# A change to a kernel

A Trainium2 kernel in raw Bass. Each change is traced through the code before it is run; then its result is given, and at the end why.

## The inputs

From the reference program:

~~~python
kernel_name = 'mk_adj_preln_d4_adj_256_60f615'
~~~

The reference program's inputs, by name, type and shape:

~~~text
x: float32 [3327, 256]
adj: float32 [3327, 3327]
L0_gnn_neigh_W: float32 [256, 256]
L0_gnn_lin_W: float32 [256, 512]
L1_gnn_W_proj: float32 [256, 256]
L1_gnn_b_proj: float32 [256]
L1_gnn_W_gcn: float32 [256, 256]
L1_gnn_b_gcn: float32 [256]
L2_gnn_W1: float32 [256, 32]
L2_gnn_W2: float32 [32, 256, 256]
L2_gnn_b: float32 [32, 256]
L3_gnn_W1: float32 [256, 256]
L3_gnn_b1: float32 [256]
L3_gnn_W2: float32 [256, 256]
L3_gnn_b2: float32 [256]
L3_gnn_W3: float32 [256, 256]
L3_gnn_b3: float32 [256]
L3_gnn_g1: float32 [256]
L3_gnn_be1: float32 [256]
L3_gnn_g2: float32 [256]
L3_gnn_be2: float32 [256]
L3_gnn_g3: float32 [256]
L3_gnn_be3: float32 [256]
~~~

## The kernel

This version passes the check below. Parts that the changes do not touch are left out, as marked.

~~~python
from contextlib import ExitStack
import concourse.bass as bass
from concourse import mybir
F32 = mybir.dt.float32
F32R = mybir.dt.float32r
BF16 = mybir.dt.bfloat16
I32 = mybir.dt.int32
ALU = mybir.AluOpType
ACT = mybir.ActivationFunctionType
AX = mybir.AxisListType
P = 128
N = 3327
T = (N + P - 1) // P
NP = T * P
F = 256
C = F // P
HB = T // 2
# ... lines 18 to 23 left out
LAYER0, LAYER1, LAYER2, LAYER3A, LAYER3B, LAYER3C = range(6)
# ... lines 25 to 29 left out
class Tile:
# ... lines 31 to 35 left out
    def prev(self):
        return Tile(self.u, 0) if self.s == 1 else Tile(self.u - 1, 1)
    def before(self, t):
        return not isinstance(self.t, int) or self.t < t
LAST = Tile(T // 2 - 1, 1)
# ... lines 41 to 51 left out
def beyond(value):
    return not isinstance(value, int) or value > 0
def column(buf, t):
    return buf[:, t:t + 1] if isinstance(t, int) else buf[:, bass.ds(t, 1)]
def build(nc, x, adjn, adjb, adjf, neigh_w, lin_wt, w_proj, b_proj, w_gcn, b_gcn, e_w1, e_w2, e_b, w1, b1, w2, b2, w3, b3,
          g1, be1, g2, be2, g3, be3, out):
    with ExitStack() as ctx:
        def sb(name, shape, dt=F32):
            return ctx.enter_context(nc.sbuf_tensor(name, shape, dt))
        def sem(name):
            return ctx.enter_context(nc.semaphore(name))
# ... lines 63 to 69 left out
        R = sb("R", [P, T, F])
        ring_at = r_at + T * F * 4
        half = HB * P
# ... lines 73 to 82 left out
        EHI, ELO = ([at(f"E{part}{s}", [P, C, 2 * F], F32R, hi_at + 8 * F * C * (2 + 2 * s + i)) for s in range(2)]
                    for i, part in enumerate(("HI", "LO")))
# ... lines 85 to 89 left out
        W = sb("W", [P, C, 2 * F])
# ... lines 91 to 93 left out
        WLO = sb("WLO", [P, C, 2 * F], F32R)
# ... lines 95 to 100 left out
        WHI = sb("WHI", [P, C, 2 * F], F32R)
        WONE = sb("WONE", [P, C, F])
        WONE_CUT = (WHI[:, 0, :].rearrange("p (a f) -> p a f", a=C), WHI[:, 1, :].rearrange("p (a f) -> p a f", a=C))
# ... lines 104 to 121 left out
        ROW = sb("ROW", [P, F])
# ... lines 123 to 127 left out
        IDN = sb("IDN", [P, P])
# ... lines 129 to 132 left out
        DINV = sb("DINV", [P, T])
# ... lines 134 to 158 left out
        x_in = [sem("x_in0"), sem("x_in1")]
        const_in, w0_in, par_in = sem("const_in"), sem("w0_in"), sem("par_in")
        nb_set, pool_set, ones_set, ident_set = sem("nb_set"), sem("pool_set"), sem("ones_set"), sem("ident_set")
        wc_done, wc_kept, w_hi, w_lo = sem("wc_done"), sem("wc_kept"), sem("w_hi"), sem("w_lo")
        st0_done, mv0_done, ve0_done, nm0_done, rstd0_done, nmr0_done = (
            sem("st0_done"), sem("mv0_done"), sem("ve0_done"), sem("nm0_done"), sem("rstd0_done"), sem("nmr0_done"))
        row0_ready, rt0_done, hthi0, htlo0, dense0_done, h0_hi, h0_lo, x0_added = (
            sem("row0_ready"), sem("rt0_done"), sem("hthi0"), sem("htlo0"), sem("dense0_done"), sem("h0_hi"),
            sem("h0_lo"), sem("x0_added"))
        raw_in = [sem(f"raw_in{i}") for i in range(4)]
        hi_ready, lo_ready, hi_used, lo_used = sem("hi_ready"), sem("lo_ready"), sem("hi_used"), sem("lo_used")
        nz_ready, nz_used = sem("nz_ready"), sem("nz_used")
        sq_ready, th_ready = sem("sq_ready"), sem("th_ready")
        cross_ready, sum_ready, sum2_ready, y_ready = (
            sem("cross_ready"), sem("sum_ready"), sem("sum2_ready"), sem("y_ready"))
        deg_kept, deg1_kept, rdeg_kept, cnt_kept = sem("deg_kept"), sem("deg1_kept"), sem("rdeg_kept"), sem("cnt_kept")
        st_done, mv_done, ve_done, rstd_done, nm_done, nmr_done = (
            sem("st_done"), sem("mv_done"), sem("ve_done"), sem("rstd_done"), sem("nm_done"), sem("nmr_done"))
        z_ready, zg_ready = sem("z_ready"), sem("zg_ready")
        row_ready, row_kept = sem("row_ready"), sem("row_kept")
        rt_done, hthi_ready, htlo_ready = sem("rt_done"), sem("hthi_ready"), sem("htlo_ready")
        ht_kept, crossb_ready = sem("ht_kept"), sem("crossb_ready")
        cmax_done, call_done, flag_done, bits_set = sem("cmax_done"), sem("call_done"), sem("flag_done"), sem("bits_set")
        frow_in, fsq_done, fval_done, fbit_done, fkeep_done, fturned, fout_ready, fout_done, frow_again = (
            sem("frow_in"), sem("fsq_done"), sem("fval_done"), sem("fbit_done"), sem("fkeep_done"), sem("fturned"),
            sem("fout_ready"), sem("fout_done"), sem("frow_again"))
        proj_done, tanh_done, h2hi_ready, h2lo_ready = (
            sem("proj_done"), sem("tanh_done"), sem("h2hi_ready"), sem("h2lo_ready"))
        dense_done, dense_kept = sem("dense_done"), sem("dense_kept")
        nst_ready, nt_done, ntt_ready = sem("nst_ready"), sem("nt_done"), sem("ntt_ready")
        dinv_pad, dinv_done = sem("dinv_pad"), sem("dinv_done")
        split_hi, split_lo, split_lo_pool = sem("split_hi"), sem("split_lo"), sem("split_lo_pool")
        ew_in = [sem("ew_in0"), sem("ew_in1")]
        ehi_ready, elo_ready = sem("ehi_ready"), sem("elo_ready")
        ein_done, ein_added = sem("ein_done"), sem("ein_added")
        out_ready, out_done = sem("out_ready"), sem("out_done")
        block = ctx.enter_context(nc.Block())
        def past(p, phases):
            return T * len([q for q in phases if q < p])
        ALL = range(6)
# ... lines 199 to 204 stand in the diff
                return RAW[:, q, :]
            return RAWX[:, q, :] if p <= LAYER1 else (RAWY, RAWZ)[q][:, :]
        def raw_landed(p, k):
            return 16 * (T // 2 * p + k.u + 1)
        def main_of(p, s):
            return pacc[s][:, 0:F]
        def cross_of(p, s):
            return pcross[s][:, 0:F] if p == LAYER0 else pacc[s][:, F:2 * F]
        def hi_of(j):
            return H[:, j, 0:F]
        def lo_of(j):
            return H[:, j, F + ONE:HC]
# ... lines 217 to 223 stand in the diff
        def weight(w, k=None):
            return WONE[:, :, :] if k is None else W[:, :, k * F:(k + 1) * F], w.rearrange("(a p) f -> p a f", p=P)
        def spread(buf, v):
            return buf[:, :], v.rearrange("(a f) -> a f", a=1).to_broadcast([P, F])
        loads_of = {
            LAYER0: [weight(w_proj, 0), weight(w_gcn, 1)],
            LAYER1: [spread(BIAS, b_gcn)],
            LAYER2: [weight(w1), spread(BIAS, b1)],
# ... lines 232 to 235 left out
        def par_count(p):
            return 16 * sum(len(loads_of[q]) for q in range(p + 1))
        @block.sync
        def _(sp):
# ... lines 240 to 245 left out
            def load_all(p, source, first=0):
                with sp.Fori(first, T // 2) as u:
# ... lines 248 to 266 left out
            with sp.If(flag):
                sp.wait_ge(lo_used, PRIME + 2 * T)
# ... lines 269 to 282 left out
            sp.wait_ge(lo_ready, RAW_PRIME + 2 * T * LAYER2 - 1)
            sp.wait_ge(hi_used, PRIME + 2 * T * LAYER2 - 1)
            sp.dma_start(EW[:, 0, :, :], e_w2[0]).then_inc(ew_in[0], 16)
            sp.wait_ge(lo_ready, RAW_PRIME + 2 * T * LAYER2)
            sp.wait_ge(hi_used, PRIME + 2 * T * LAYER2)
# ... lines 288 to 292 left out
            sp.wait_ge(dense_done, T * LAYER2)
            for p in (LAYER2, LAYER3A, LAYER3B, LAYER3C):
                load_all(p, adjb)
        @block.gpsimd
        def _(pool):
# ... lines 298 to 312 left out
            def norm0(k):
                pool.wait_ge(mv0_done, k.t + 1)
                nc.gpsimd.tensor_tensor(column(VE, k.t), MV0[:, k.s, 1:2], EPSC[:, :], ALU.add).then_inc(ve0_done, 1)
                nc.gpsimd.tensor_tensor(column(NM0, k.t), MV0[:, k.s, 0:1], MINUS[:, :], ALU.mult).then_inc(nm0_done, 1)
                pool.wait_ge(ve0_done, k.t + 1)
                nc.gpsimd.tensor_tensor(column(RSTD, k.t), column(VE, k.t), HALF[:, 0:1], ALU.pow).then_inc(rstd0_done, 1)
                pool.wait_ge(rstd0_done, k.t + 1)
                pool.wait_ge(nm0_done, k.t + 1)
                nc.gpsimd.tensor_tensor(column(NMR, k.t), column(NM0, k.t), column(RSTD, k.t), ALU.mult).then_inc(
                    nmr0_done, 1)
            tiles(pool, norm0, TAIL, 2)
# ... lines 324 to 334 stand in the diff
                    if p == LAYER1 and isinstance(k.t, int) and k.t == 1:
                        pool.wait_ge(deg_kept, T)
                        pool.wait_ge(ident_set, 4)
                        nc.gpsimd.tensor_tensor(DEG[:, :], DEG[:, :], PAD[:, :], ALU.add).then_inc(dinv_pad, 1)
                        pool.wait_ge(dinv_pad, 1)
                        nc.gpsimd.tensor_tensor(DINV[:, :], DEG[:, :], HALF[:, :], ALU.pow).then_inc(dinv_done, 1)
                    if p == LAYER1:
                        pool.wait_ge(par_in, par_count(p))
# ... lines 343 to 347 left out
                    if beyond(n):
# ... lines 349 to 351 left out
                    nc.gpsimd.tensor_tensor(NM[:, :], MV[:, 0:1], MINUS[:, :], ALU.mult).then_inc(nm_done, 1)
                    pool.wait_ge(nm_done, n + 1)
                    nc.gpsimd.tensor_tensor(NMR[:, 0:1], NM[:, :], RSTD[:, 0:1], ALU.mult).then_inc(nmr_done, 1)
# ... lines 355 to 360 left out
        def _(act):
            act.sem_inc(lo_ready, RAW_PRIME)
            act.sem_inc(hi_used, PRIME)
            act.sem_inc(lo_used, PRIME)
# ... lines 365 to 373 left out
            def hi(p, k, q):
                n = 2 * T * p + 2 * k.t + q
                if p == LAYER1:
                    act.wait_ge(th_ready, 2 * k.t + q + 1)
                else:
                    act.wait_ge(raw_in[2 * k.s + q], raw_landed(p, k))
                act.wait_ge(hi_used, n + 1)
                act.wait_ge(lo_ready, n + 3)
                nc.scalar.activation(HI[:, q, :], raw_of(p, k, q), ACT.Copy).then_inc(hi_ready, 1)
            def cross(p, k):
                n = T * p + k.t
                act.wait_ge(lo_used, PRIME + 2 * (n + 1))
                if beyond(n):
                    act.wait_ge(sum_ready, n)
                nc.scalar.activation(CROSS[:, :], cross_of(p, k.s), ACT.Copy).then_inc(cross_ready, 1)
            def row(p, k):
                n = T * p + k.t
                if p < LAYER3A:
                    act.wait_ge(nmr_done, n + 1)
                    if beyond(n):
# ... lines 394 to 396 left out
                elif p < LAYER3C:
                    act.wait_ge(row_ready, n + 1)
                    nc.scalar.activation(R[:, k.t, :], ROW[:, :], ACT.Copy).then_inc(row_kept, 1)
            def turned(p, k):
# ... lines 401 to 404 left out
                if beyond(n):
                    act.wait_ge(dense_done, n)
                if p == LAYER1 and beyond(k.t):
                    act.wait_ge(ht_kept, k.t)
                nc.scalar.activation(HTHI[:, :], pt[:, 0:F], ACT.Copy).then_inc(hthi_ready, 1)
            def dense_1(p, k):
                n = T * p + k.t
                if p == LAYER0:
# ... lines 413 to 417 left out
                    if beyond(k.t):
# ... lines 419 to 426 left out
            def dense_2(p, k):
                if p == LAYER0:
                    act.wait_ge(dense_done, k.t + 1)
                    nc.scalar.activation(HN[:, k.t, :], pd[:, F:2 * F], ACT.Copy).then_inc(dense_kept, 1)
            def cut_h(p, j):
                act.wait_ge(lo_used, PRIME + 2 * T * p - (j < HB))
                src = cut_source(p)
                if p == LAYER2:
                    act.wait_ge(ein_added, EIN_PRIME + 2 * T * (E_GROUPS - 1) + min(2 * j + 3, 2 * T))
                    act.wait_ge(ein_done, EIN_PRIME + T * (E_GROUPS - 1) + j + 1)
                else:
                    act.wait_ge(dense_kept, T * (p - 1) + j + 1)
                if p in L3:
                    nc.scalar.activation(hi_of(j), src[:, j, :], ACT.Copy, scale=DINV[:, j:j + 1]).then_inc(split_hi, 1)
                else:
                    nc.scalar.activation(hi_of(j), src[:, j, :], ACT.Copy).then_inc(split_hi, 1)
            def cut_some(p, j0, j1):
                for j in range(j0, j1):
                    cut_h(p, j)
            def params(p):
# ... lines 447 to 453 left out
                for dst, src in loads_of[p]:
                    act.dma_start(dst, src).then_inc(par_in, 16)
            def weights_hi(p):
                if p not in (LAYER1, LAYER3C):
                    act.wait_ge(par_in, par_count(p))
                    whole, high = (W, WHI) if p == LAYER0 else (WONE, WONE_CUT[0])
                    nc.scalar.activation(high[:, :, :], whole[:, :, :], ACT.Copy).then_inc(w_hi, 1)
# ... lines 461 to 466 left out
            def row0(k):
                act.wait_ge(nmr0_done, k.t + 1)
                if beyond(k.t - 1):
# ... lines 470 to 472 left out
            def turned0(k):
                act.wait_ge(rt0_done, k.t + 1)
                if beyond(k.t - 1):
                    act.wait_ge(dense0_done, k.t - 1)
                nc.scalar.activation(hthi[k.s][:, :], prow[k.s][:, 0:F], ACT.Copy).then_inc(hthi0, 1)
            def keep0(k):
                act.wait_ge(dense0_done, k.t + 1)
                nc.scalar.activation(hi_of(k.t), pden[k.s][:, 0:F], ACT.Copy).then_inc(h0_hi, 1)
            def step0(k):
                if k.before(T - 1):
                    turned0(k.next())
                if beyond(k.t):
                    keep0(k.prev())
                if k.before(T - 3):
                    row0(k.next().next().next())
            first = Tile(0, 0)
            row0(first)
            row0(first.next())
            turned0(first)
            row0(first.next().next())
            tiles(act, step0, TAIL, 2, lambda: hi(LAYER0, first, 0))
            keep0(LAST)
            hi(LAYER0, first, 1)
# ... lines 496 to 498 left out
            weights_hi(LAYER0)
# ... lines 500 to 512 left out
            for p in ALL:
                def into_layer2():
                    def cut_turned(j0, j1):
                        for j in range(j0, j1):
                            act.wait_ge(ht_kept, j + 1)
                            act.wait_ge(lo_used, PRIME + 2 * T * LAYER2 - (j < HB))
                            nc.scalar.activation(hi_of(j), HN[:, j, :], ACT.Copy).then_inc(split_hi, 1)
# ... lines 520 to 523 left out
                    prev = LAST.prev()
                    cross(LAYER1, prev)
                    row(LAYER1, prev)
                    cut_turned(0, FIRST_CUTS)
                    turned(LAYER1, prev)
                    act.wait_ge(hi_used, PRIME + 2 * T * LAYER2)
                    act.wait_ge(lo_ready, RAW_PRIME + 2 * T * LAYER2)
                    cut_e(0, 0)
                    cross(LAYER1, LAST)
                    dense_1(LAYER1, prev)
                    cut_turned(FIRST_CUTS, HB)
                    row(LAYER1, LAST)
                    cut_turned(HB, HB + 4)
                    turned(LAYER1, LAST)
                    cut_turned(HB + 4, T - 1)
                    dense_1(LAYER1, LAST)
                    cut_turned(T - 1, T)
                    params(LAYER2)
                    weights_hi(LAYER2)
                    act.wait_ge(lo_used, PRIME + 2 * T * LAYER2)
# ... lines 544 to 547 left out
                    act.wait_ge(elo_ready, E_GROUPS)
                    act.wait_ge(ein_done, EIN_PRIME + T * (E_GROUPS - 1))
                    hi(LAYER2, first, 0)
                    hi(LAYER2, first, 1)
                    cut_some(LAYER2, 0, T)
                def into_layer1():
                    prev = LAST.prev()
                    cross(LAYER0, prev)
# ... lines 556 to 567 stand in the diff
                    cut_some(LAYER1, HB, HB + 6)
                    row(LAYER0, LAST)
                    dense_2(LAYER0, prev)
                    cut_some(LAYER1, HB + 6, HB + 8)
                    turned(LAYER0, LAST)
                    cut_some(LAYER1, HB + 8, T - 1)
                    dense_1(LAYER0, LAST)
                    dense_2(LAYER0, LAST)
                    cut_some(LAYER1, T - 1, T)
                    params(LAYER1)
                def step(k):
                    if p <= LAYER1 and k is LAST:
                        (into_layer1, into_layer2)[p]()
                        return
                    if p == LAYER2:
                        act.wait_ge(nt_done, k.t + 1)
                        nc.scalar.activation(NTT[:, :], pnode[:, 0:P], ACT.Copy).then_inc(ntt_ready, 1)
                    old = beyond(k.t)
                    new = k.before(T - 1)
                    if old:
                        cross(p, k.prev())
                    if new:
                        squashed(p, k.next(), 0)
                        hi(p, k.next(), 0)
                    if beyond(k.t - 1):
                        dense_2(p, k.prev().prev())
                    if old:
                        row(p, k.prev())
                    if new:
                        squashed(p, k.next(), 1)
                    if old:
                        turned(p, k.prev())
                    if new:
                        hi(p, k.next(), 1)
                    if old:
                        dense_1(p, k.prev())
                tiles(act, step)
                if p <= LAYER1:
# ... lines 606 to 627 stand in the diff
        @block.vector
        def _(dve):
            nc.vector.memset(H[:, :, F:F + ONE].bitcast(F32), 1.0).then_inc(ones_set, 1)
            nc.vector.memset(ONEB[:, :], 1.0).then_inc(ones_set, 1)
            def positive(p, k, q):
                if p == LAYER0:
                    n = 2 * k.t + q
                    dve.wait_ge(raw_in[2 * k.s + q], raw_landed(p, k))
                    dve.wait_ge(nz_used, n + 1)
                    nc.vector.tensor_scalar(NZ[:, q, :], raw_of(p, k, q), 0.0, None, ALU.is_gt).then_inc(nz_ready, 1)
            def squared(p, k, q):
                if p == LAYER1:
                    raw = raw_of(p, k, q)
                    dve.wait_ge(raw_in[2 * k.s + q], raw_landed(p, k))
                    nc.vector.scalar_tensor_tensor(out=raw, in0=raw, scalar=0.0, in1=raw, op0=ALU.max,
                                                   op1=ALU.mult).then_inc(sq_ready, 1)
            def lo(p, k, q):
                n = 2 * T * p + 2 * k.t + q
                dve.wait_ge(hi_ready, n + 1)
                dve.wait_ge(lo_used, n + 1)
                nc.vector.tensor_tensor(LO[:, q, :], raw_of(p, k, q), HI[:, q, :].bitcast(F32),
                                        ALU.subtract).then_inc(lo_ready, 1)
            def sums(p, k):
                n, t = T * p + k.t, k.t
                if p == LAYER0:
                    deg = pacc[k.s][:, F:F + 1]
                    dve.wait_ge(lo_used, PRIME + 2 * (n + 1))
# ... lines 655 to 663 left out
                if p == LAYER0:
                    dve.wait_ge(rdeg_kept, t + 1)
                    nc.vector.scalar_tensor_tensor(out=X[:, t, :], in0=SUM[:, :], scalar=RDEG[:, 0:1],
                                                   in1=X[:, t, :], op0=ALU.mult, op1=ALU.add).then_inc(y_ready, 1)
                elif p in (LAYER1, LAYER2):
                    nc.vector.scalar_tensor_tensor(out=X[:, t, :], in0=SUM[:, :], scalar=0.0, in1=X[:, t, :],
                                                   op0=ALU.max, op1=ALU.add).then_inc(y_ready, 1)
                else:
                    nc.vector.tensor_scalar(SUM2[:, :], SUM[:, :], 0.0, column(DINV, t), ALU.max,
                                            ALU.mult).then_inc(sum2_ready, 1)
                    dve.wait_ge(sum2_ready, past(p, L3) + t + 1)
# ... lines 675 to 677 left out
                nc.vector.bn_stats(ST[:, :], Y[:, :] if p in L3 else X[:, t, :]).then_inc(st_done, 1)
                if beyond(n):
# ... lines 680 to 687 left out
            def scaled(p, k):
                n = T * p + k.t
                m = past(p, L3) + k.t
                if p not in L3:
                    return
                dve.wait_ge(rstd_done, n + 1)
                nc.vector.tensor_scalar(SUM2[:, :], Y[:, :], MV[:, 0:1], RSTD[:, 0:1], ALU.subtract,
                                        ALU.mult).then_inc(z_ready, 1)
                dve.wait_ge(z_ready, m + 1)
                nc.vector.tensor_tensor(SUM2[:, :], SUM2[:, :], GAIN[:, :], ALU.mult).then_inc(zg_ready, 1)
                dve.wait_ge(zg_ready, m + 1)
                if p != LAYER3C:
                    dve.wait_ge(rt_done, n)
                    if beyond(m):
# ... lines 702 to 707 left out
            def turned(p, k):
# ... lines 709 to 711 left out
                nc.vector.tensor_tensor(HTLO[:, :], pt[:, 0:F], HTHI[:, :].bitcast(F32), ALU.subtract).then_inc(
                    htlo_ready, 1)
            def dense(p, k):
                if p == LAYER0:
                    dve.wait_ge(h2hi_ready, k.t + 1)
                    nc.vector.tensor_tensor(H2LO[:, :], H2[:, :], H2HI[:, :].bitcast(F32), ALU.subtract).then_inc(
                        h2lo_ready, 1)
                if p in (LAYER2, LAYER3A, LAYER3B):
                    dve.wait_ge(dense_done, T * p + k.t + 1)
                    nc.vector.tensor_tensor((R if p == LAYER2 else HN)[:, k.t, :], pd[:, 0:F], BIAS[:, :],
                                            ALU.add).then_inc(dense_kept, 1)
            def node(p, k):
                if p == LAYER2:
                    if beyond(k.t):
                        dve.wait_ge(nt_done, k.t)
                    nc.vector.tensor_copy(NST[:, 0:K], NODE[:, k.t, :]).then_inc(nst_ready, 1)
            def cut_h(p, j):
                src = cut_source(p)
                dve.wait_ge(split_hi, cuts_before(p) + j + 1)
                if p in L3:
                    nc.vector.scalar_tensor_tensor(out=lo_of(j), in0=src[:, j, :], scalar=DINV[:, j:j + 1],
                                                   in1=hi_of(j).bitcast(F32), op0=ALU.mult,
                                                   op1=ALU.subtract).then_inc(split_lo, 1)
                else:
                    nc.vector.tensor_tensor(lo_of(j), src[:, j, :], hi_of(j).bitcast(F32), ALU.subtract).then_inc(
# ... lines 737 to 743 stand in the diff
                    cuts[0] += 1
                    dve.wait_ge(w_hi, cuts[0])
                    whole, high, low = (W, WHI[:, :, :], WLO) if p == LAYER0 else (WONE, *WONE_CUT)
                    nc.vector.tensor_tensor(low[:, :, :], whole[:, :, :], high.bitcast(F32), ALU.subtract).then_inc(w_lo, 1)
                dve.wait_ge(par_in, par_count(p))
            hthi, htlo = [HTHI, H2HI], [HTLO, H2LO]
            def stats0(k):
                if isinstance(k.t, int) and k.t in (0, AHEAD):
                    dve.wait_ge(x_in[k.t // AHEAD], 16)
                nc.vector.bn_stats(ST0[:, k.s, :], X[:, k.t, :]).then_inc(st0_done, 1)
            def moments0(k):
                dve.wait_ge(st0_done, k.t + 1)
                if beyond(k.t - 1):
# ... lines 757 to 760 left out
            def turned0(k):
                dve.wait_ge(hthi0, k.t + 1)
                if beyond(k.t - 1):
                    dve.wait_ge(dense0_done, k.t - 1)
                nc.vector.tensor_tensor(htlo[k.s][:, :], prow[k.s][:, 0:F], hthi[k.s][:, :].bitcast(F32),
                                        ALU.subtract).then_inc(htlo0, 1)
            def keep0(k):
                dve.wait_ge(h0_hi, k.t + 1)
                nc.vector.tensor_tensor(lo_of(k.t), pden[k.s][:, 0:F], hi_of(k.t).bitcast(F32), ALU.subtract).then_inc(
# ... lines 770 to 772 left out
            def step0(k):
                if k.before(T - 1):
                    turned0(k.next())
                if k.before(T - AHEAD):
                    stats0(Tile(k.u + AHEAD // 2, k.s))
                if beyond(k.t):
                    keep0(k.prev())
                if k.before(T - AHEAD):
                    moments0(Tile(k.u + AHEAD // 2, k.s))
            first = Tile(0, 0)
# ... lines 783 to 786 left out
            nc.vector.tensor_tensor(WLO[:, :, :], W[:, :, :], WHI[:, :, :].bitcast(F32), ALU.subtract).then_inc(w_lo, 1)
            turned0(first)
            tiles(dve, step0, TAIL, 2)
            keep0(LAST)
            for q in range(2):
                positive(LAYER0, first, q)
                lo(LAYER0, first, q)
            dve.wait_ge(w_hi, 2)
            nc.vector.tensor_tensor(ENLO[:, :, :], EN[:, :, :], ENHI[:, :, :].bitcast(F32), ALU.subtract).then_inc(w_lo, 1)
            weights_lo(LAYER0)
            def general():
# ... lines 798 to 803 left out
                with dve.If(flag):
                    dve.wait_ge(bits_set, NBITS)
                    with dve.Fori(0, T) as t:
                        dve.wait_ge(frow_in, 16 * (t + 1))
                        nc.vector.scalar_tensor_tensor(out=FTMP[:, :], in0=FROW[:, :], scalar=0.0, in1=FROW[:, :],
                                                       op0=ALU.max, op1=ALU.mult).then_inc(fsq_done, 1)
# ... lines 810 to 832 left out
                        nc.vector.tensor_scalar(ROOM[:, :], FCNT[:, :], -1.0, float(TOP), ALU.mult,
# ... lines 834 to 841 left out
                        nc.vector.scalar_tensor_tensor(out=FKEEP[:, :], in0=FKEEP[:, :], scalar=ROOM[:, :],
                                                       in1=FTMP[:, :], op0=ALU.is_le, op1=ALU.mult).then_inc(
# ... lines 844 to 849 left out
                        nc.vector.tensor_tensor(FROW[:, :], FROW[:, :], FKEEP[:, :], ALU.mult).then_inc(
# ... lines 851 to 853 left out
            for p in ALL:
                early = p <= LAYER1
                def into_layer2():
                    def cut_turned(j):
                        dve.wait_ge(split_hi, T + j + 1)
                        nc.vector.tensor_tensor(lo_of(j), HN[:, j, :], hi_of(j).bitcast(F32), ALU.subtract).then_inc(
                            split_lo, 1)
                    def cut_e(i, s):
                        dve.wait_ge(ehi_ready, i + 1)
                        nc.vector.tensor_tensor(ELO[s][:, :, :], EW[:, s, :, :], EHI[s][:, :, :].bitcast(F32),
                                                ALU.subtract).then_inc(elo_ready, 1)
                    def add(i, t, k):
                        if isinstance(i, int) and i + k == 0:
                            nc.vector.tensor_scalar(ACC[:, t, :], pein[t % 4][:, 0:F], NODE[:, t, 0:1], None,
                                                    ALU.mult).then_inc(ein_added, 1)
                            return
                        nc.vector.scalar_tensor_tensor(out=ACC[:, t, :], in0=pein[t % 4][:, k * F:(k + 1) * F],
                                                       scalar=column(NODE[:, t, :], 2 * i + k), in1=ACC[:, t, :],
                                                       op0=ALU.mult, op1=ALU.add).then_inc(ein_added, 1)
                    def group(i, s, begin=False, end=False):
                        done = EIN_PRIME + i * 2 * T
                        for t in range(T):
# ... lines 876 to 889 left out
                            if end and t > 1:
                                cut_h(LAYER2, t - 2)
                        dve.wait_ge(ein_added, done + 2 * T - 2)
                        add(i, T - 1, 1)
                    prev = LAST.prev()
                    sums(LAYER1, prev)
                    for j in range(FIRST_CUTS):
                        cut_turned(j)
                    turned(LAYER1, prev)
# ... lines 899 to 901 left out
                    weights_lo(LAYER2)
# ... lines 903 to 907 left out
                    node(LAYER2, first)
                    group(E_GROUPS - 1, 1, end=True)
                    dve.wait_ge(ein_done, EIN_PRIME + T * E_GROUPS)
                    lo(LAYER2, first, 0)
                    cut_some(LAYER2, T - 2, T)
                def into_layer1():
                    prev = LAST.prev()
                    sums(LAYER0, prev)
                    counted(LAYER0, LAST)
                    general()
                    squared(LAYER1, first, 0)
# ... lines 919 to 925 stand in the diff
                    turned(LAYER0, LAST)
                    cut_some(LAYER1, HB + 6, T - 1)
                    lo(LAYER1, first, 1)
                    dense(LAYER0, LAST)
                    squared(LAYER1, first.next(), 0)
                    cut_some(LAYER1, T - 1, T)
                    weights_lo(LAYER1)
                def step(k):
                    old = beyond(k.t)
                    new = k.before(T - 1)
                    if p <= LAYER1 and k is LAST:
                        (into_layer1, into_layer2)[p]()
                        return
                    if old:
                        sums(p, k.prev())
                    if not early:
                        lo(p, k, 1)
                    if new:
                        squared(p, k.next(), 1)
                        positive(p, k.next(), 0)
                    if new and early:
                        lo(p, k.next(), 0)
                    if old:
                        scaled(p, k.prev())
                    if new:
                        if not early:
                            lo(p, k.next(), 0)
                        node(p, k.next())
                        positive(p, k.next(), 1)
                    if old:
                        turned(p, k.prev())
                    if k.before(T - 2):
                        squared(p, k.next().next(), 0)
                    if new and early:
                        lo(p, k.next(), 1)
                    if old:
                        dense(p, k.prev())
                    counted(p, k)
                tiles(dve, step)
                if p <= LAYER1:
# ... lines 966 to 982 stand in the diff
            def cut_product(psum, lhs, rhs):
                for a in range(C):
                    for i, (l, r) in enumerate(((0, 0), (0, 1), (1, 0))):
# ... lines 986 to 1005 stand in the diff
                        b = q * HB + j
                        cut_is_there(j)
                        begin = q == 0 and j == 0
                        if p == LAYER0:
                            nc.tensor.matmul(pacc[s][:, 0:F + 2], lhs, H[:, b, 0:F + 2], start=begin,
                                             stop=end and j == HB - 1)
                            mm = nc.tensor.matmul(pcross[s][:, 0:F], lhs, lo_of(b), start=begin,
                                                  stop=end and j == HB - 1)
# ... lines 1014 to 1027 stand in the diff
                        pe.wait_ge(nz_ready, 2 * k.t + q + 1)
                        for j in range(HB):
# ... lines 1030 to 1035 stand in the diff
                    return
                pe.wait_ge(row_ready, n + 1)
                if beyond(n):
                    pe.wait_ge(htlo_ready, n)
                for a in range(C):
                    mm = nc.tensor.transpose(pt[:, a * P:(a + 1) * P], ROW[:, a * P:(a + 1) * P], IDN[:, :])
                mm.then_inc(rt_done, 1)
            cuts_of = {LAYER0: 3, LAYER1: 3, LAYER2: 4, LAYER3A: 5, LAYER3B: 6}
            w = (WHI, WLO)
            ht = (HTHI, HTLO)
            h2 = (H2HI, H2LO)
            def dense_a(p, k):
                n = T * p + k.t
                if p == LAYER3C:
                    return
                pe.wait_ge(htlo_ready, n + 1)
                pe.wait_ge(w_lo, cuts_of[p])
                if beyond(n):
                    pe.wait_ge(dense_kept, n)
                if p == LAYER0:
                    for b in range(C):
                        mm = cut_product(pd[:, b * P:(b + 1) * P], lambda l, a: w[l][:, a, b * P:(b + 1) * P],
                                         lambda r, a: ht[r][:, a * P:(a + 1) * P])
                    mm.then_inc(proj_done, 1)
                elif p == LAYER1:
                    cut_product(pd[:, 0:K], lambda l, a: ht[l][:, a * P:(a + 1) * P],
                                lambda r, a: (ENHI, ENLO)[r][:, a, :]).then_inc(dense_done, 1)
                else:
                    cut_product(pd[:, 0:F], lambda l, a: ht[l][:, a * P:(a + 1) * P],
                                lambda r, a: WONE_CUT[r][:, a, :]).then_inc(dense_done, 1)
            def dense_b(p, k):
                if p == LAYER0:
                    pe.wait_ge(h2lo_ready, k.t + 1)
                    cut_product(pd[:, F:2 * F], lambda l, a: h2[l][:, a * P:(a + 1) * P],
                                lambda r, a: w[r][:, a, F:2 * F]).then_inc(dense_done, 1)
            pe.wait_ge(w0_in, 48)
            for f in range(C):
                for a in range(C):
                    mm = nc.tensor.matmul(pd[:, f * F:(f + 1) * F], R[:, T - 4 + a, f * P:(f + 1) * P],
                                          R[:, T - 2 + a, :],
                                          start=a == 0, stop=a == C - 1)
            mm.then_inc(wc_done, 1)
            rows, hthi, htlo = [ROW, Y], [HTHI, H2HI], [HTLO, H2LO]
            def turn0(k):
                pe.wait_ge(row0_ready, k.t + 1)
                if beyond(k.t - 1):
                    pe.wait_ge(htlo0, k.t - 1)
                for a in range(C):
                    mm = nc.tensor.transpose(prow[k.s][:, a * P:(a + 1) * P], rows[k.s][:, a * P:(a + 1) * P],
                                             IDN[:, :])
                mm.then_inc(rt0_done, 1)
            def step0(k):
                if k.before(T - 2):
                    turn0(k.next().next())
                pe.wait_ge(htlo0, k.t + 1)
                if beyond(k.t - 1):
# ... lines 1092 to 1105 left out
            def general():
                pe.wait_ge(flag_done, 1)
                flag = pe.value_load(FLAG[0:1, 0:1], min_val=0, max_val=1)
                with pe.If(flag):
                    with pe.Fori(0, T) as t:
                        pe.wait_ge(fkeep_done, t + 1)
                        for b in range(FBLOCKS):
                            if b >= 2:
                                pe.wait_ge(fout_ready, FBLOCKS * t + b - 1)
                            for c in range(4 * b, min(4 * b + 4, T)):
                                mm = nc.tensor.transpose(pturn[b % 2][:, (c % 4) * P:(c % 4 + 1) * P],
                                                         FROW[:, c * P:(c + 1) * P], IDN[:, :])
                            mm.then_inc(fturned, 1)
                pe.wait_ge(flag_done, 1)
            for p in ALL:
                if p == LAYER2:
                    def group(i, s, between={}):
                        pe.wait_ge(elo_ready, i + 1)
                        for t in range(T):
                            if t in between:
# ... lines 1126 to 1132 stand in the diff
                                        lambda r, a: (EHI, ELO)[r][s][:, a, :]).then_inc(ein_done, 1)
                    group(0, 0, {3: lambda: turn(LAYER1, LAST), 5: lambda: dense_a(LAYER1, LAST)})
                    group(1, 1)
                    with pe.Fori(1, E_GROUPS // 2) as g:
                        group(2 * g, 0)
                        group(2 * g + 1, 1)
                def step(k):
                    n = T * p + k.t
                    if p == LAYER2:
                        if not beyond(k.t):
# ... lines 1143 to 1145 left out
                        if beyond(k.t):
                            pe.wait_ge(ntt_ready, k.t)
                        nc.tensor.transpose(pnode[:, 0:P], NST[:, :], IDN[:, :]).then_inc(nt_done, 1)
                    if beyond(n - 1):
                        pe.wait_ge(sum_ready, n - 1)
                        if p == LAYER0:
                            pe.wait_ge(cnt_kept, k.t - 1)
                    part(p, k, 0, False)
                    part(p, k, 0, True)
# ... lines 1155 to 1169 stand in the diff
                    if p == LAYER2:
                        pe.wait_ge(ntt_ready, k.t + 1)
                        nc.tensor.matmul(pacc[k.s][:, 0:F], NTT[:, :], NB[:, :], start=False, stop=False,
                                         skip_group_check=True)
                    part(p, k, 1, True)
                    if into_layer1:
                        general()
                        turn(p, k.prev())
                        dense_a(p, k.prev())
                    elif beyond(k.t):
                        dense_a(p, k.prev())
# ... lines 1181 to 1217 left out
~~~

## The check

Each version is built for the chip and then run in the instruction-level simulator with its race detector on. The run must end, and the outputs must be finite and agree with the reference within bounds. A version can fail by a data race, a semaphore race, a deadlock, NaN or inf, wrong values, a read of memory that it has not written, or a refusal by the build. The simulator fills memory that was never written with NaN and refuses most reads of bytes that still belong to an earlier tile.

## Change 1, to the kernel above

~~~diff
--- before.py
+++ after.py
@@ -199,6 +199,7 @@
         DENSE = (LAYER0, LAYER1, LAYER2, LAYER3A, LAYER3B)
         L3 = (LAYER3A, LAYER3B, LAYER3C)
         E_GROUPS = K // 2
+        POOL_FIRST, POOL_SECOND = 4, 3
         FBLOCKS = -(-T // 4)
         def raw_of(p, k, q):
             if k.s == 0:
@@ -217,7 +218,15 @@
         def cuts_before(p):
             return 0 if p == LAYER1 else T * p
         FIRST_CUTS = 5
-        BY_POOL = 7
+        def by_pool(p):
+            if p == LAYER1:
+                return list(range(7))
+            return [*range(POOL_FIRST), *range(HB, HB + POOL_SECOND)] if p in L3 else []
+        def low_parts(p, j):
+            pool = j in by_pool(p)
+            before = sum(len(by_pool(q)) for q in range(p))
+            same = len([i for i in range(j + 1) if (i in by_pool(p)) == pool])
+            return (split_lo_pool, before + same) if pool else (split_lo, cuts_before(p) - before + same)
         def cut_source(p):
             return {LAYER1: HN, LAYER2: ACC, LAYER3A: R, LAYER3B: HN, LAYER3C: HN}[p]
         OVERLAP = (LAYER1, LAYER3A, LAYER3B, LAYER3C)
@@ -324,11 +333,19 @@
             for p in ALL:
                 def norm(k):
                     n = T * p + k.t
+                    after = p + 1 if p + 1 in L3 else None
+                    if after and k is LAST:
+                        for j in by_pool(after):
+                            src = cut_source(after)
+                            pool.wait_ge(split_hi, cuts_before(after) + j + 1)
+                            nc.gpsimd.scalar_tensor_tensor(out=lo_of(j), in0=src[:, j, :], scalar=DINV[:, j:j + 1],
+                                                           in1=hi_of(j).bitcast(F32), op0=ALU.mult,
+                                                           op1=ALU.subtract).then_inc(split_lo_pool, 1)
                     if p == LAYER0 and k is LAST:
                         pool.wait_ge(cmax_done, 1)
                         nc.gpsimd.partition_all_reduce(CALL[:, :], CMAX[:, :], P, bass.bass_isa.ReduceOp.max).then_inc(
                             call_done, 1)
-                        for j in range(BY_POOL):
+                        for j in by_pool(LAYER1):
                             pool.wait_ge(split_hi, j + 1)
                             nc.gpsimd.tensor_tensor(lo_of(j), HN[:, j, :], hi_of(j).bitcast(F32), ALU.subtract).then_inc(
                                 split_lo_pool, 1)
@@ -556,12 +573,12 @@
                     dense_2(LAYER0, prev.prev())
                     row(LAYER0, prev)
                     general()
-                    cut_some(LAYER1, 0, BY_POOL)
+                    cut_some(LAYER1, 0, len(by_pool(LAYER1)))
                     squashed(LAYER1, first, 0)
                     turned(LAYER0, prev)
                     hi(LAYER1, first, 0)
                     cross(LAYER0, LAST)
-                    cut_some(LAYER1, BY_POOL, HB)
+                    cut_some(LAYER1, len(by_pool(LAYER1)), HB)
                     dense_1(LAYER0, prev)
                     squashed(LAYER1, first, 1)
                     hi(LAYER1, first, 1)
@@ -606,22 +623,19 @@
                     continue
                 after = p + 1 if p + 1 in OVERLAP else None
                 if after:
-                    for j in range(HB):
-                        cut_h(after, j)
+                    hi(after, first, 0)
+                    cut_some(after, 0, HB)
                 cross(p, LAST)
                 if after:
-                    hi(after, first, 0)
-                dense_2(p, LAST.prev())
+                    cut_some(after, HB, HB + 4)
+                    hi(after, first, 1)
                 row(p, LAST)
                 if after:
-                    hi(after, first, 1)
+                    cut_some(after, HB + 4, T - 4)
                 turned(p, LAST)
                 dense_1(p, LAST)
-                dense_2(p, LAST)
                 if after:
-                    for j in range(HB, T):
-                        cut_h(after, j)
-                if after:
+                    cut_some(after, T - 4, T)
                     params(after)
                     weights_hi(after)
             act.wait_ge(out_done, 16 * T)
@@ -737,7 +751,8 @@
                         split_lo, 1)
             def cut_some(p, j0, j1):
                 for j in range(j0, j1):
-                    cut_h(p, j)
+                    if j not in by_pool(p):
+                        cut_h(p, j)
             cuts = [2]
             def weights_lo(p):
                 if p in (LAYER0, LAYER2, LAYER3A, LAYER3B):
@@ -919,7 +934,7 @@
                     squared(LAYER1, first, 1)
                     turned(LAYER0, prev)
                     lo(LAYER1, first, 0)
-                    cut_some(LAYER1, BY_POOL, HB)
+                    cut_some(LAYER1, 0, HB)
                     dense(LAYER0, prev)
                     sums(LAYER0, LAST)
                     cut_some(LAYER1, HB, HB + 6)
@@ -966,17 +981,20 @@
                     continue
                 after = p + 1 if p + 1 in OVERLAP else None
                 if after:
-                    for j in range(HB):
-                        cut_h(after, j)
+                    lo(after, first, 0)
+                    cut_some(after, 0, HB)
                 sums(p, LAST)
                 if after:
-                    lo(after, first, 0)
+                    cut_some(after, HB, HB + 6)
                 scaled(p, LAST)
+                if after:
+                    cut_some(after, HB + 6, T - 4)
                 turned(p, LAST)
+                if after:
+                    cut_some(after, T - 4, T - 1)
                 dense(p, LAST)
                 if after:
-                    for j in range(HB, T):
-                        cut_h(after, j)
+                    cut_some(after, T - 1, T)
                     weights_lo(after)
         @block.tensor
         def _(pe):
@@ -986,20 +1004,16 @@
                         mm = nc.tensor.matmul(psum, lhs(l, a), rhs(r, a), start=a == 0 and i == 0,
                                               stop=a == C - 1 and i == 2)
                 return mm
-            def part(p, k, q, low, between={}):
+            def part(p, k, q, low, between={}, blocks=(0, HB)):
                 n = 2 * T * p + 2 * k.t + q
                 s = k.s
                 end = q == 1
                 def cut_is_there(j):
                     if p and isinstance(k.t, int) and k.t == 0:
-                        b = q * HB + j
-                        if p == LAYER1 and b < BY_POOL:
-                            pe.wait_ge(split_lo_pool, b + 1)
-                        else:
-                            pe.wait_ge(split_lo, cuts_before(p) + b + 1 - BY_POOL)
+                        pe.wait_ge(*low_parts(p, q * HB + j))
                 if not low:
                     pe.wait_ge(hi_ready, n + 1)
-                    for j in range(HB):
+                    for j in range(*blocks):
                         if j in between:
                             between[j]()
                         lhs = HI[:, q, j * P:(j + 1) * P]
@@ -1014,14 +1028,16 @@
                         else:
                             both = bass.AP(H, b * HC, [[T * HC, P], [F + ONE, 2], [1, F]])
                             mm = nc.tensor.matmul(pacc[s][:, :], lhs, both, start=begin, stop=end and j == HB - 1)
-                    mm.then_inc(hi_used, 1)
+                    if blocks[1] == HB:
+                        mm.then_inc(hi_used, 1)
                 else:
                     w = F + 2 if p == LAYER0 else F
                     pe.wait_ge(lo_ready, RAW_PRIME + n + 1)
-                    for j in range(HB):
+                    for j in range(*blocks):
                         mm = nc.tensor.matmul(pacc[s][:, 0:w], LO[:, q, j * P:(j + 1) * P], H[:, q * HB + j, 0:w],
                                               start=False, stop=False, skip_group_check=True)
-                    mm.then_inc(lo_used, 1)
+                    if blocks[1] == HB:
+                        mm.then_inc(lo_used, 1)
             def count(p, k):
                 if p == LAYER0:
                     for q in range(2):
@@ -1030,6 +1046,7 @@
                             mm = nc.tensor.matmul(pcnt[k.s][:, 0:2], NZ[:, q, j * P:(j + 1) * P], ONEB[:, :],
                                                   start=q == 0 and j == 0, stop=q == 1 and j == HB - 1)
                         mm.then_inc(nz_used, 1)
+            TURN_AT, DENSE_AT = 6, 11
             def turn(p, k):
                 n = T * p + k.t
                 if p == LAYER3C:
@@ -1126,7 +1143,7 @@
                                 between[t]()
                             last = t - 4 if t >= 4 else max(v for v in range(T) if v % 4 == t)
                             done = EIN_PRIME + (i - (t < 4)) * 2 * T
-                            pe.wait_ge(split_lo, T + t + 1 - BY_POOL)
+                            pe.wait_ge(split_lo, T + t + 1 - len(by_pool(LAYER1)))
                             pe.wait_ge(ein_added, done + min(2 * last + 3, 2 * T))
                             left = (H[:, t, 0:F], lo_of(t))
                             cut_product(pein[t % 4][:, :], lambda l, a: left[l][:, a * P:(a + 1) * P],
@@ -1155,15 +1172,19 @@
                     count(p, k)
                     if beyond(k.t - 1):
                         dense_b(p, k.prev().prev())
-                    between = {}
-                    if p == LAYER1 and not beyond(k.t):
-                        dense_b(LAYER0, LAST.prev())
-                        between = {6: lambda: turn(LAYER0, LAST), 11: lambda: dense_a(LAYER0, LAST),
-                                   HB - 1: lambda: dense_b(LAYER0, LAST)}
-                    elif p in OVERLAP and not beyond(k.t):
-                        turn(p - 1, LAST)
-                        dense_a(p - 1, LAST)
-                    part(p, k, 1, False, between)
+                    if p in OVERLAP and not beyond(k.t):
+                        if p == LAYER1:
+                            dense_b(LAYER0, LAST.prev())
+                        most = (0, HB - 1)
+                        part(p, k, 1, False, {TURN_AT: lambda: turn(p - 1, LAST),
+                                              DENSE_AT: lambda: dense_a(p - 1, LAST)}, most)
+                        part(p, k, 1, True, blocks=most)
+                        if p == LAYER1:
+                            dense_b(LAYER0, LAST)
+                        part(p, k, 1, False, blocks=(HB - 1, HB))
+                        part(p, k, 1, True, blocks=(HB - 1, HB))
+                        return
+                    part(p, k, 1, False)
                     into_layer1 = p == LAYER0 and k is LAST
                     if beyond(k.t) and not into_layer1:
                         turn(p, k.prev())
~~~

### Trace

1. The hunks, in order.
 - Constants `POOL_FIRST, POOL_SECOND = 4, 3`.
 - `by_pool` and `low_parts` replace `BY_POOL`; they index `split_lo` and `split_lo_pool`.
 - Pool `norm`: low halves of H written by `gpsimd.scalar_tensor_tensor` before the norm of LAST.
 - Act `into_layer1`: the same ranges, renamed.
 - Act tail: `hi(after, first, 0)` moves first, cuts are regrouped, `dense_2` goes.
 - DVE `cut_some` skips pool tiles; the `into_layer1` range becomes (0, HB).
 - DVE tail: regrouped.
 - PE `part` gains `blocks`; `hi_used`/`lo_used` rise only when `blocks[1] == HB`.
 - PE group wait: renamed.
 - PE step: first overlapped tile split 12 + 1 blocks, with turn and dense in between, on pacc[0], pt and pd.

2. Counts. T = 26, HB = 13. For layer 3 `by_pool` is [0,1,2,3,13,14,15]. Do the semaphore values agree? LAYER1: DVE adds 19 to `split_lo`, pool 7. `cut_turned` adds 26 (45). LAYER2 j waits 52 - 7 + j + 1, which starts at 46. LAYER3A: pool j=0 waits 7 + 1, j=15 waits 7 + 7 = 14; DVE j=4 waits 78 - 7 + 1 = 72 and j=16 waits 71 + 10 = 81, after 4..12 gave nine. LAYER3B starts at 104 - 14 = 90 = 71 + 19. LAYER3C starts at 130 - 21 = 109 = 90 + 19. All match. The E wait is T + t + 1 - 7 = 20 + t, and 19 + (t + 1) is delivered.

3. Who writes each low half? DVE `cut_some` drops j in `by_pool(p)`, pool writes exactly those, and act still cuts every high half because its own `cut_some` is unfiltered. LAYER1's (0, HB) yields 7..12 on DVE, as before. No tile is written twice or missed.

4. Could pool stall? It waits `split_hi` for j = 13..15 before norm(LAST). Act reaches those in `cut_some(after, HB, HB + 4)`, ahead of `row(p, LAST)`. Before that act needs `cross(p, LAST)` and `lo_used` at the end of layer p, both from PE's last tile, which needs `lo(p, LAST, 1)` from DVE's step. None needs norm(LAST). DVE then needs `rstd_done` in `scaled(LAST)`, which pool supplies afterwards. No cycle.

5. Moved `hi(after, first, 0)`: its waits travel inside it, among them `hi_used >= n + 1` and `lo_ready >= n + 3`. The priming values lie in omitted lines, but these tests are unchanged and refer to earlier parts on the same HI slot. PE issues part(LAST, 0) without any of the cuts now placed behind this hi. The same holds for `lo(after, first, 0)`, which follows `lo(p, LAST, 1)` in order.

6. PE in the overlapped tile, L3. Before turn at j=6 it waits b = 13..18. Pool gives 13..15; DVE gives 16..18 before `scaled`; act has cut 13..16 and, after `row`, 17..21, all ahead of its `turned(LAST)`. For p-1 = LAYER2 the act row waits `nmr_done`, which pool gives after its seven low halves. Turn therefore runs.

7. Before dense_a at j=11 PE waits b up to 23, since `between[j]()` comes before `cut_is_there(j)`. Act cuts 22 and 23 follow `turned(LAST)` and `dense_1(LAST)`. Turned needs `rt_done`, already issued at j=6. Does `dense_1` for p >= 2 wait on this dense_a? Its tail is omitted; the kept copy for these layers is in DVE `dense`, and nothing printed shows such a wait. Cut 24 needs `dense_kept` of tile 24, which comes from PE's step(LAST).

8. After dense_a: DVE `dense(LAST)`, then act cut 25, DVE cut 25, `weights_lo`, and `lo(p, first, 1)` in step(first). PE's part-low over blocks 0..11 waits for that last item while holding back block 12. None of those DVE items needs this low part of PE: they need `dense_done`, `split_hi`, `w_hi`, `par_in`, `hi_ready` and, from the layer before, `lo_used`. The printed part of `params` has no wait; its head is omitted.

9. LAYER1 variant: `dense_b(LAYER0, LAST)` now follows part-low of 12 blocks. That waits for `lo(LAYER1, first, 1)`, which DVE issues before `dense(LAYER0, LAST)`, so it does not need dense_b. Then dense_b gives `dense_done`, act keeps tile 25 and cuts it, and block 12 proceeds.

10. Accumulation. `begin` is true only for q=0, j=0, so no restart happens in the split. Block 12 carries `stop`; the low matmuls before and after it have `start=False, skip_group_check=True`. The Trainium skill's PSUM page says `last_mm` has no observable effect and a matmul without `first_mm` adds where the bit is set; pacc's bits were set by q=0. Turn and dense start groups in pt and pd, as the old LAYER1 interleave did. Sums only change order.

11. Increments: the second pair of `part` calls gives one `hi_used` and one `lo_used`, as one full call did. The early `return` skips nothing printed for k.t = 0: turn and dense need `beyond(k.t)`, and NTT needs LAYER2.

12. Overwrites under pool's reads. HN[:, 0] is rewritten by LAYER3B's DVE `dense`, which waits `dense_done`; PE issued that only after `low_parts` waits covering pool 0..3 and 13..15. R is rewritten by `row` in 3A after `row_ready`, which follows pool's next norm. Pool's lo writes follow act's `split_hi`, and that followed `lo_used`. DINV is pool's own old write; no printed line waits on `dinv_done`, though the act cut also reads DINV before raising `split_hi`.

13. Is the pool operand set legal? All operands are SBUF, fp32 with a [P,1] scalar, and an F32R destination as its LAYER1 `tensor_tensor` already used. The Trainium skill bars GpSimd from PSUM; whether `scalar_tensor_tensor` is accepted there it does not say. This remains open.

14. Removed act `dense_2` calls acted only for LAYER0, and the tail runs for p >= 2, so no wait is lost.

15. Weighing: no cycle, miscount or unordered access appears. The riskiest new access is pool's low cut; `pool.wait_ge(split_hi, cuts_before(after) + j + 1)` closes its inputs and `pe.wait_ge(*low_parts(p, q * HB + j))` its reader. The remaining doubt is a build refusal of that op, then an omitted wait. A pass is forecast.

Verdict before the run: it passes the check (chance of passing: 75 in 100).

### Result

The version was refused by the build.

~~~text
ValueError: I-989: Engine Pool is invalid for TensorScalarPtr instruction. Must be DVE. A scalar_tensor_tensor runs only on the Vector engine (DVE), and the compiler refuses the program. Use nc.vector.scalar_tensor_tensor
  line 305, in build: @block.gpsimd
  line 376, in _: tiles(pool, norm)
  line 51, in tiles: step(Tile(t // 2, t % 2) if t < T - 1 else LAST)
  line 341, in norm: nc.gpsimd.scalar_tensor_tensor(out=lo_of(j), in0=src[:, j, :], scalar=DINV[:, j:j + 1],
~~~

## Trying a fix

The build refuses `nc.gpsimd.scalar_tensor_tensor` at line 341: its TensorScalarPtr form runs only on DVE. Change 1 added that call in `norm`; step 13 left its legality open. Pool can form `src * DINV - hi` from `tensor_tensor` operations, with a semaphore between product and difference. Moving the cuts to DVE would drop the change's purpose.

A second fault likely waits in the DVE tail. For LAYER3A and LAYER3B, `cut_some(after, HB, HB + 6)` needs cuts 17 and 18 before `scaled(p, LAST)`. Act makes them only after `row(p, LAST)`, which waits `row_ready`, likely raised in the left-out end of `scaled`. Step 6 gives both orders but misses that cycle. DVE can stop at HB + 4, where act stops before `row`.

~~~diff
--- before.py
+++ after.py
@@ -189,4 +189,5 @@
         dinv_pad, dinv_done = sem("dinv_pad"), sem("dinv_done")
         split_hi, split_lo, split_lo_pool = sem("split_hi"), sem("split_lo"), sem("split_lo_pool")
+        scaled_pool = sem("scaled_pool")
         ew_in = [sem("ew_in0"), sem("ew_in1")]
         ehi_ready, elo_ready = sem("ehi_ready"), sem("elo_ready")
@@ -336,10 +337,13 @@
                     after = p + 1 if p + 1 in L3 else None
                     if after and k is LAST:
-                        for j in by_pool(after):
+                        for i, j in enumerate(by_pool(after)):
                             src = cut_source(after)
                             pool.wait_ge(split_hi, cuts_before(after) + j + 1)
-                            nc.gpsimd.scalar_tensor_tensor(out=lo_of(j), in0=src[:, j, :], scalar=DINV[:, j:j + 1],
-                                                           in1=hi_of(j).bitcast(F32), op0=ALU.mult,
-                                                           op1=ALU.subtract).then_inc(split_lo_pool, 1)
+                            nc.gpsimd.tensor_tensor(lo_of(j).bitcast(F32), src[:, j, :],
+                                                    DINV[:, j:j + 1].to_broadcast([P, F]), ALU.mult).then_inc(
+                                scaled_pool, 1)
+                            pool.wait_ge(scaled_pool, len(by_pool(after)) * (after - LAYER3A) + i + 1)
+                            nc.gpsimd.tensor_tensor(lo_of(j), lo_of(j).bitcast(F32), hi_of(j).bitcast(F32),
+                                                    ALU.subtract).then_inc(split_lo_pool, 1)
                     if p == LAYER0 and k is LAST:
                         pool.wait_ge(cmax_done, 1)
@@ -986,8 +990,8 @@
                 sums(p, LAST)
                 if after:
-                    cut_some(after, HB, HB + 6)
+                    cut_some(after, HB, HB + 4)
                 scaled(p, LAST)
                 if after:
-                    cut_some(after, HB + 6, T - 4)
+                    cut_some(after, HB + 4, T - 4)
                 turned(p, LAST)
                 if after:
~~~

Pool already runs `tensor_tensor`, and the fp32 view keeps the product unrounded until the difference is written as F32R. `scaled_pool` reaches 7, 14 and 21 over the three layers, while `split_lo_pool` still rises once per tile. DVE cut 16 now precedes `scaled`, and cuts 17 to 21 follow it, so act's `row` can proceed. New risks are the broadcast SBUF operand on Pool and left-out waits in the tails; a pass is likelier than not. Chance of passing: 80 in 100.

The patched version was refused by the build.

~~~text
DOES NOT COMPILE: [INTERNAL_ERROR] [NCC_INLA001] Unhandled exception with message: === BIR verification failed ===
Reason: Instruction output is consumed by FP32r matmult I-7400 but is not rounded to FP32r
Instruction: I-989
Opcode: TensorTensor
Instruction Source: (TensorTensor: I-989)Source Kernel "kernel:"File "kernel.py",line 342
Output index: 0
Argument AP:
Access Pattern: [[13416,128],[1,256]]
Offset: 260
Memory Location: {H}@SB<0,43136>(128x53664)#Internal DebugInfo: <H||[128, 26, 516]>
~~~

### A second try, on top of the first

The first cause holds: TensorScalarPtr on Pool is gone. The first patch fell short in where it put the product. Line 342 writes `lo_of(j).bitcast(F32)`, offset 260 of `H`. The FP32r matmul I-7400 consumes those bytes, and the verifier demands that every writer there round to FP32r; the later `ALU.subtract` does not excuse it.

The product needs an fp32 place outside `H`. `HN[:, j, :]` serves all three layers. For LAYER3B and LAYER3C it is the source, which act has read before `split_hi`, and no other printed line reads it afterwards. For LAYER3A the source is `R`, and `HN` is likely idle until DVE `dense` of LAYER3A, which follows PE's `low_parts` waits. A new buffer could exceed SBUF; overwriting `R` could destroy a value left-out lines read.

~~~diff
--- before.py
+++ after.py
@@ -340,9 +340,9 @@
                             src = cut_source(after)
                             pool.wait_ge(split_hi, cuts_before(after) + j + 1)
-                            nc.gpsimd.tensor_tensor(lo_of(j).bitcast(F32), src[:, j, :],
+                            nc.gpsimd.tensor_tensor(HN[:, j, :], src[:, j, :],
                                                     DINV[:, j:j + 1].to_broadcast([P, F]), ALU.mult).then_inc(
                                 scaled_pool, 1)
                             pool.wait_ge(scaled_pool, len(by_pool(after)) * (after - LAYER3A) + i + 1)
-                            nc.gpsimd.tensor_tensor(lo_of(j), lo_of(j).bitcast(F32), hi_of(j).bitcast(F32),
+                            nc.gpsimd.tensor_tensor(lo_of(j), HN[:, j, :], hi_of(j).bitcast(F32),
                                                     ALU.subtract).then_inc(split_lo_pool, 1)
                     if p == LAYER0 and k is LAST:
~~~

The only Pool write to `H` in this loop is now the F32R difference, so the FP32r demand is met. The product in `HN` stays fp32, `scaled_pool` orders its use, and no count changes. The main risk is a left-out reader or alias of `HN` that expects the unscaled value. The reordered tails have not yet been run either, so a second fault there could still show. A pass remains likelier. Chance of passing: 77 in 100.

The patched version passed the check.

The pass shows that the product in `HN` and the difference in `H` both build and give right values; it was not run on a chip. The patch cures the fault for the check, and Pool keeps its seven low halves per layer. The shift of the DVE tail's cuts to HB + 4 was not tested alone, so the suspected cycle is not proven. `row_ready`'s increment and the idleness of `HN` were guessed at left-out lines. "every writer there" goes beyond the message, which names one TensorTensor output.

## Why change 1 failed

The deciding rule comes from the build's message: an instruction form belongs to particular engines, and `scalar_tensor_tensor` belongs to DVE alone. Before the change these low halves were made by DVE's `cut_h`. The second refusal adds a rule: this output, read by an FP32r matmul, had to be rounded to FP32r where it was written, even though a later instruction overwrites it.

On a chip. The build refuses this version, so no program exists and nothing reaches a chip.

The trace in hindsight. Step 13 asked the right question about `nc.gpsimd.scalar_tensor_tensor` but left it open, and step 15 still forecast a pass. Its argument from `tensor_tensor` covers the operand types, not the instruction.

The printed code gave a signal. The other printed `scalar_tensor_tensor` calls are `nc.vector`, while the printed Pool arithmetic is `tensor_tensor` and `partition_all_reduce`. A product of per-partition values there, as in `column(NM0, k.t), column(RSTD, k.t), ALU.mult`, also goes through `tensor_tensor`. A form new to its engine deserved the top of the ranking.

The counts in step 2 recount correctly. The orders of steps 4 to 12 were not reached in the failing version, because the build stopped first. Step 6 is unsound, and with it the "no cycle" of step 15: it follows act's `row(p, LAST)` only for LAYER2. For LAYER3A and LAYER3B that `row` waits on `row_ready`, whose increment is not printed and probably stands at the end of DVE's `scaled`. If so, DVE's cut 17 before `scaled` waits for a `split_hi` that act raises only after `row`.

To carry over. When a change moves work from the Vector engine to GpSimd, check the engine of each instruction form separately: here `tensor_tensor` built on Pool, and `scalar_tensor_tensor`, which runs only on DVE, was refused. When one instruction is then split in two, check the place of the intermediate value too: an fp32 product should not be written unrounded through a tensor that an FP32r matmul reads, here `H`. An unanswered legality question about an instruction that is certain to be emitted should outweigh closed ordering arguments.
